# Splitting ScalarE's one-hot row work for the slot table into four quarters spread over the first two steps of a group, with new counts on its semaphores

A Trainium2 kernel in raw Bass, reviewed for correctness before it was run.

## The reference

~~~python
import numpy as np
import jax
import jax.numpy as jnp
def _softmax(x, axis=-1):
    return jax.nn.softmax(x, axis=axis)
def _gelu(x):
    return jax.nn.gelu(x, approximate=True)
def _silu(x):
    return jax.nn.silu(x)
def _sigmoid(x):
    return jax.nn.sigmoid(x)
def _layernorm(x, axis=-1, eps=1e-05):
    m = jnp.mean(x, axis=axis, keepdims=True)
    v = jnp.var(x, axis=axis, keepdims=True)
    return (x - m) / jnp.sqrt(v + eps)
def _scatter_add(tgt, idx, src, axis=0):
    return tgt.at[idx].add(src)
def _segment_sum(src, seg, n):
    return jax.ops.segment_sum(src, seg, n)
kernel_name = 'mk_flamingo_gated_d1_seqx_r4_173103'
def setup_inputs(seed: int=0):
    np.random.seed(seed)
    _w = jnp.asarray
    def _rec_inputs():
        import jax
        import jax.numpy as jnp
        _rk = jax.random.key(seed)
        x = -0.0003929 + 0.9999 * jax.random.normal(jax.random.fold_in(_rk, 1), (32, 112, 256), jnp.float32)
        _lenS = 112 - jax.random.randint(jax.random.fold_in(_rk, 7), (32,), 0, max(1, 112 // 4) + 1, jnp.int32)
        _lenS2 = 375 - jax.random.randint(jax.random.fold_in(_rk, 8), (32,), 0, max(1, 375 // 4) + 1, jnp.int32)
        _ctx_1024P = jax.random.normal(jax.random.fold_in(_rk, 11), (32, 16, 256), jnp.float32)
        _ctx_1024c = jax.random.dirichlet(jax.random.fold_in(_rk, 511), 0.3 * jnp.ones((16,), jnp.float32), (32, 375))
        _ctx_1024t = jnp.einsum('bsk,bkd->bsd', _ctx_1024c, _ctx_1024P)
        _ctx_1024t = _ctx_1024t * jax.lax.rsqrt(jnp.mean(jnp.square(_ctx_1024t)) + 1e-12) * 0.953939
        ctx_1024 = 2.81802e-05 + 1.00001 * (_ctx_1024t + 0.3 * jax.random.normal(jax.random.fold_in(_rk, 611), (32, 375, 256), jnp.float32))
        _g = jax.random.normal(jax.random.fold_in(_rk, 9001), (2, 1), jnp.float32)
        _g = jnp.sign(_g) * jnp.maximum(jnp.abs(_g), 1.0) + (_g == 0) * 1.0
        g_xattn = _g[0]
        g_ffn = _g[1]
        return (x, ctx_1024, g_xattn, g_ffn)
    x, ctx_1024, g_xattn, g_ffn = _rec_inputs()
    def _L0_xattn_setup():
        import jax, jax.numpy as jnp
        import numpy as np
        DIM = 256
        SCALE_DIM = 4
        QK_DIM = DIM // SCALE_DIM
        B, S = (4, 1024)
        key = jax.random.key(seed)
        ks = jax.random.split(key, 8)
        std = 1.0 / np.sqrt(DIM)
        return {'q': jax.random.normal(ks[0], (B, S, DIM), jnp.float32), 'k': jax.random.normal(ks[1], (B, S, DIM), jnp.float32), 'v': jax.random.normal(ks[2], (B, S, DIM), jnp.float32), 'Wq': jax.random.normal(ks[3], (QK_DIM, DIM), jnp.float32) * std, 'bq': jnp.zeros((QK_DIM,), jnp.float32), 'Wk': jax.random.normal(ks[4], (QK_DIM, DIM), jnp.float32) * std, 'bk': jnp.zeros((QK_DIM,), jnp.float32), 'Wv': jax.random.normal(ks[5], (DIM, DIM), jnp.float32) * std, 'bv': jnp.zeros((DIM,), jnp.float32)}
    _L0_xattn_all = _L0_xattn_setup()
    _L0_xattn_in = {k: v for k, v in _L0_xattn_all.items() if k in ('Wq', 'bq', 'Wk', 'bk', 'Wv', 'bv')}
    del _L0_xattn_all
    def _L0_ffn_setup():
        import jax, jax.numpy as jnp
        import numpy as np
        TOP_K = 2
        CAPACITY = 1024
        EPS = 1e-06
        W_SCALE = 0.02
        def _rms(x, w):
            return x * jax.lax.rsqrt(jnp.mean(x * x, axis=-1, keepdims=True) + EPS) * w
        key = jax.random.key(seed)
        ks = jax.random.split(key, 8)
        B, S, H, F, E = (8, 1024, 256, 512, 8)
        F4 = F // 4
        return {'hidden_states': jax.random.normal(ks[0], (B, S, H), jnp.float32), 'Wr': jax.random.normal(ks[1], (H, E), jnp.float32) * W_SCALE, 'norm_w': jnp.ones((E, H), jnp.float32), 'Wg': jax.random.normal(ks[2], (E, H, F), jnp.float32) * W_SCALE, 'Wu': jax.random.normal(ks[3], (E, H, F), jnp.float32) * W_SCALE, 'Wd': jax.random.normal(ks[4], (E, F, H), jnp.float32) * W_SCALE, 'f_norm': jnp.ones((H,), jnp.float32), 'fWg': jax.random.normal(ks[5], (H, F4), jnp.float32) * W_SCALE, 'fWu': jax.random.normal(ks[6], (H, F4), jnp.float32) * W_SCALE, 'fWd': jax.random.normal(ks[7], (F4, H), jnp.float32) * W_SCALE}
    _L0_ffn_all = _L0_ffn_setup()
    _L0_ffn_in = {k: v for k, v in _L0_ffn_all.items() if k in ('Wr', 'norm_w', 'Wg', 'Wu', 'Wd', 'f_norm', 'fWg', 'fWu', 'fWd')}
    del _L0_ffn_all
    return {'x': x, 'ctx_1024': ctx_1024, 'g_xattn': g_xattn, 'g_ffn': g_ffn, 'L0_xattn_Wq': _L0_xattn_in['Wq'], 'L0_xattn_bq': _L0_xattn_in['bq'], 'L0_xattn_Wk': _L0_xattn_in['Wk'], 'L0_xattn_bk': _L0_xattn_in['bk'], 'L0_xattn_Wv': _L0_xattn_in['Wv'], 'L0_xattn_bv': _L0_xattn_in['bv'], 'L0_ffn_Wr': _L0_ffn_in['Wr'], 'L0_ffn_norm_w': _L0_ffn_in['norm_w'], 'L0_ffn_Wg': _L0_ffn_in['Wg'], 'L0_ffn_Wu': _L0_ffn_in['Wu'], 'L0_ffn_Wd': _L0_ffn_in['Wd'], 'L0_ffn_f_norm': _L0_ffn_in['f_norm'], 'L0_ffn_fWg': _L0_ffn_in['fWg'], 'L0_ffn_fWu': _L0_ffn_in['fWu'], 'L0_ffn_fWd': _L0_ffn_in['fWd']}
def reference(x, ctx_1024, g_xattn, g_ffn, L0_xattn_Wq, L0_xattn_bq, L0_xattn_Wk, L0_xattn_bk, L0_xattn_Wv, L0_xattn_bv, L0_ffn_Wr, L0_ffn_norm_w, L0_ffn_Wg, L0_ffn_Wu, L0_ffn_Wd, L0_ffn_f_norm, L0_ffn_fWg, L0_ffn_fWu, L0_ffn_fWd):
    import jax
    import jax.numpy as jnp
    def _L0_xattn_ref(q, k, v, Wq, bq, Wk, bk, Wv, bv):
        import jax, jax.numpy as jnp
        import numpy as np
        DIM = 256
        SCALE_DIM = 4
        QK_DIM = DIM // SCALE_DIM
        B, S = (4, 1024)
        scale = jnp.asarray(np.sqrt(QK_DIM), q.dtype)
        qp = jnp.einsum('bsd,ed->bse', q, Wq) + bq
        kp = jnp.einsum('bsd,ed->bse', k, Wk) + bk
        vp = jnp.einsum('bsd,ed->bse', v, Wv) + bv
        z = jnp.einsum('bqe,bke->bqk', qp, kp)
        z = jax.nn.sigmoid(z / scale)
        return jnp.einsum('bqk,bkd->bqd', z, vp)
    def _L0_ffn_ref(hidden_states, Wr, norm_w, Wg, Wu, Wd, f_norm, fWg, fWu, fWd):
        import jax, jax.numpy as jnp
        import numpy as np
        TOP_K = 2
        CAPACITY = 1024
        EPS = 1e-06
        W_SCALE = 0.02
        def _rms(x, w):
            return x * jax.lax.rsqrt(jnp.mean(x * x, axis=-1, keepdims=True) + EPS) * w
        B, S, H = hidden_states.shape
        E = Wr.shape[1]
        N = B * S
        x = hidden_states.reshape(N, H)
        probs = jax.nn.softmax(x @ Wr, axis=-1)
        w_topk, e_topk = jax.lax.top_k(probs, TOP_K)
        e_flat = e_topk.reshape(-1)
        oh = jax.nn.one_hot(e_flat, E, dtype=jnp.int32)
        pos = jnp.take_along_axis(jnp.cumsum(oh, axis=0) - 1, e_flat[:, None], axis=1)[:, 0]
        keep = pos < CAPACITY
        x_rep = jnp.repeat(x, TOP_K, axis=0)
        buf = jnp.zeros((E, CAPACITY, H), x.dtype).at[e_flat, pos].set(x_rep, mode='drop')
        h = _rms(buf, norm_w[:, None, :])
        gate = jax.nn.gelu(jnp.einsum('ech,ehf->ecf', h, Wg), approximate=False)
        up = jnp.einsum('ech,ehf->ecf', h, Wu)
        buf_out = jnp.einsum('ecf,efh->ech', gate * up, Wd) + buf
        exp_out = buf_out[e_flat, jnp.minimum(pos, CAPACITY - 1)]
        contrib = w_topk.reshape(-1)[:, None] * exp_out * keep[:, None].astype(x.dtype)
        combined = x + contrib.reshape(N, TOP_K, H).sum(axis=1)
        overflow = (~keep).reshape(N, TOP_K).any(axis=1)
        fh = _rms(x, f_norm)
        fout = jax.nn.gelu(fh @ fWg, approximate=False) * (fh @ fWu) @ fWd + x
        out = jnp.where(overflow[:, None], fout, combined)
        return out.reshape(B, S, H)
    x = x + jnp.tanh(g_xattn[0]) * _L0_xattn_ref(_layernorm(x, axis=-1), ctx_1024, ctx_1024, L0_xattn_Wq, L0_xattn_bq, L0_xattn_Wk, L0_xattn_bk, L0_xattn_Wv, L0_xattn_bv)
    x = x + jnp.tanh(g_ffn[0]) * _L0_ffn_ref(_layernorm(x, axis=-1), L0_ffn_Wr, L0_ffn_norm_w, L0_ffn_Wg, L0_ffn_Wu, L0_ffn_Wd, L0_ffn_f_norm, L0_ffn_fWg, L0_ffn_fWu, L0_ffn_fWd)
    return x
_drawn_inputs = setup_inputs
def setup_inputs(seed=0):
    import zlib
    import numpy as np
    out = dict(_drawn_inputs(seed))
    spreads = {'L0_xattn_bq': (0.0, 0.271),
     'L0_xattn_bk': (0.0, 0.1),
     'L0_xattn_bv': (0.0, 0.1),
     'L0_ffn_norm_w': (1.0, 0.6),
     'L0_ffn_f_norm': (1.0, 0.6)}
    factors = {'L0_ffn_Wr': 8.0,
     'L0_ffn_Wg': 8.0,
     'L0_ffn_Wu': 8.0,
     'L0_ffn_Wd': 8.0,
     'L0_ffn_fWg': 8.0,
     'L0_ffn_fWu': 8.0,
     'L0_ffn_fWd': 8.0}
    for name, (base, spread) in spreads.items():
        noise = np.random.default_rng([zlib.crc32(name.encode()), seed]).standard_normal(out[name].shape)
        drawn = base * np.exp(spread * noise) if base else spread * noise
        out[name] = jnp.asarray(drawn.astype(out[name].dtype))
    for name, factor in factors.items():
        out[name] = (out[name] * factor).astype(out[name].dtype)
    return out
~~~

## The kernel before

This version passed the check below.

Parts that the change does not touch are left out, as marked.

~~~python
import numpy as np
import concourse.bass as bass
from concourse import mybir
from contextlib import ExitStack
F32 = mybir.dt.float32
F32R = mybir.dt.float32r
I32 = mybir.dt.int32
U32 = mybir.dt.uint32
ALU = mybir.AluOpType
ACT = mybir.ActivationFunctionType
AX = mybir.AxisListType
B, S, H, C = 32, 112, 256, 375
KC = C // 3
QK = 64
E, F, FB = 8, 512, 128
E2 = E + 2
CAP = 1024
N = B * S
G = 4
UNIT = 256
COLS = E * CAP // 128
FCOLS = 32
TABLE = COLS + FCOLS
UNITS = 48
PAY = 272
W_FB, W_INV, W_NONE = H + E, H + E + 1, H + E + 2
DUMMY = UNIT
LN_EPS, RMS_EPS = 1e-5, 1e-6
# ... lines 29 to 59 left out
def build(nc, x, ctx_rows, g2, wqT, bq, wkT, bk, wvT, bv, wr, norms, wg, wu, wd, fwg, fwu, fwd, out):
    stack = ExitStack()
    with stack:
        def sb(name, shape, dt=F32):
            return stack.enter_context(nc.sbuf_tensor(name, shape, dt))
        def sem(name):
            return stack.enter_context(nc.semaphore(name))
        payload = nc.dram_tensor("payload", [N, PAY], F32).ap()
# ... lines 68 to 141 left out
        lc = sb("lc", [S, 2, G * 3])
        off = sb("off", [S, G * 3, 128])
        hot_lo = sb("hot_lo", [S, G * 3, 128], F32R)
        hot_col = sb("hot_col", [S, G * 3, TABLE], F32R)
        table = sb("table", [128, TABLE])
# ... lines 147 to 182 left out
        bank = [stack.enter_context(nc.psum_tensor(f"bank{i}", [128, 512], F32)) for i in range(8)]
# ... lines 184 to 189 left out
        r_tot = ps_s[:, 0:E + 2]
        names = ("const_in wts_in w_aff c_gp c_dve c_tanh dve_own act_own pool_own "
                 "st1 rs1_ok y_ok yT_ps c0_ps c1_ps yT_ok c0_ok c1_ok kp_ps qp_ps kp_ok qp_ok s_ps z_ok "
                 "av_ps av_ok o_ps x1_ok st2 rs3_ok h_ok base_ok zs_ok inv_ok inv_rd hT_ps hT_ok lg_ps lg_ok "
                 "top_ok ex_ok pos_ps pos_rd cnt2_ok pos2_ps pos2_rd wd_ok lc_ok hlo_ok hot_ok carried tab_ps tab_ok ext_out "
                 "tot_ps plan_ok rows_ok fill_out raw_gu raw_dn gu_hi gu_split wd_hi wd_split gT_ps gT_hi gT_ok wi_ok hw_ok yo_ok yo_free "
                 "dn_ps settled").split()
# ... lines 197 to 209 left out
        LAST = B // G - 1
        N_CONST = 8
        def groups(engine, body, between=None, before_tail=None, first=0, loop=(2, 7), last=LAST + 3):
# ... lines 213 to 220 left out
            for j in range(loop[1], last):
                body(j)
        def there(j, k, off):
            return not isinstance(j, int) or 0 <= G * j + k + off < B
        def group_there(j, off):
            return not isinstance(j, int) or 0 <= j + off <= LAST
        block = stack.enter_context(nc.Block())
        @block.sync
        def _(sp):
# ... lines 230 to 264 left out
            def steps(j):
                n = Counts(sp, j)
                for k in range(4):
# ... lines 268 to 272 left out
                    if there(j, k, -1):
# ... lines 274 to 278 left out
                        sp.dma_start(out[bass.ds(row, S), :], base[:, p, :]).then_inc(base_out[p], 16)
                    if k == 0 and group_there(j, -2):
                        n.wait(s["wd_ok"], 1, -1)
                        with nc.allow_non_contiguous_dma(reason="64 B of weights per token"):
# ... lines 283 to 344 left out
                        own.link(gp.tensor_scalar(arg3[:, p, 0:1], mv2[:, p, 1:2], 1.0 + RMS_EPS, RMS_EPS * LN_EPS, ALU.mult, ALU.add))
                        gp.tensor_tensor(rs3[:, p, 0:1], arg3[:, p, 0:1], exph[:], ALU.pow).then_inc(s["rs3_ok"], 1)
                        own.link(gp.tensor_scalar(arg3[:, p, 1:2], mv2[:, p, 1:2], 1.0, LN_EPS, ALU.mult, ALU.add))
                        own.link(gp.tensor_tensor(rs3[:, p, 1:2], arg3[:, p, 1:2], exph[:], ALU.pow))
                        n.wait(s["rs3_ok"], 4, k)
                        own.put(gp.tensor_tensor(rs3[:, p, 2:3], arg3[:, p, 0:1], rs3[:, p, 0:1], ALU.mult))
                        own.put(gp.tensor_tensor(ab[:, p, 2:3], mv2[:, p, 0:1], rs3[:, p, 1:2], ALU.mult))
                        own.link(gp.tensor_scalar(ab[:, p, 0:1], rs3[:, p, 1:2], tg[0:S, 1:2], 1.0, ALU.mult, ALU.add))
                        own.link(gp.tensor_scalar(ab[:, p, 1:2], ab[:, p, 2:3], tg[0:S, 1:2], -1.0, ALU.mult, ALU.mult))
                        n.wait(s["inv_rd"], 4, k - 2)
                        gp.tensor_tensor(inv_t[:, p, :], rs3[:, p, 1:2], rs3[:, p, 2:3], ALU.mult).then_inc(s["inv_ok"], 1)
                        n.wait(base_out[p], 32, 16 * ((k - 1) // 2))
                        settle(pool, s["settled"])
                        gp.tensor_scalar(base[:, p, :], x1[:, p, :], ab[:, p, 0:1], ab[:, p, 1:2], ALU.mult, ALU.add).then_inc(s["base_ok"], 1)
                own.restart()
            for t in range(2):
                pool.wait_ge(s["st1"], t + 1)
                own.link(gp.tensor_scalar(arg1[:, t, :], mv1[:, t, 1:2], 1.0, LN_EPS, ALU.mult, ALU.add))
                gp.tensor_tensor(rs1[:, t, :], arg1[:, t, :], exph[:], ALU.pow).then_inc(s["rs1_ok"], 1)
            own.restart()
            groups(pool, steps)
            pool.wait_ge(s["plan_ok"], 1)
            pool.wait_ge(s["ext_out"], 16 * (B // G))
            pool.wait_ge(s["fill_out"], 16)
            for p in range(2):
                pool.wait_ge(h_out[p], 16 * B // 2)
                pool.wait_ge(base_out[p], 16 * B // 2)
            pool.wait_ge(s["rows_ok"], 1)
            def gather(u, col):
                own.put(gp.tensor_copy(sidx_u[:, bass.ds(u, 1), :].rearrange("p o c -> p (o c)"), sidx[:, bass.ds(col, 2)]))
                own.link(gp.tensor_copy(gidx_now[:], gidx[:, bass.ds(col, 2)]))
                for i in range(2):
                    gp.indirect_dma_start(out=hg[:, i, :], out_offset=None, in_=payload,
                                          in_offset=bass.IndirectOffsetOnAxis(ap=gidx_now[:, i:i + 1], axis=0)).then_inc(hg_in[i], 16)
            def ahead(u, parity):
                col = pool.value_load(ucol[0:1, bass.ds(u + 1, 1)], min_val=0, max_val=TABLE - 2)
                pool.wait_ge(s["wi_ok"], pool.snap(u + 1))
                settle(pool, s["settled"])
                gp.tensor_tensor(hw[:, bass.ds(parity * 2, 2), :], hg[:, :, 0:H], wi_next[:].unsqueeze(2).to_broadcast([128, 2, H]),
                                 ALU.mult).then_inc(s["hw_ok"], 1)
                pool.wait_ge(s["hw_ok"], pool.snap(u + 1))
                pool.wait_ge(s["gT_ps"], pool.snap(u + 1))
                gather(u + 1, col)
            def scatter(u):
                pool.wait_ge(s["yo_ok"], pool.snap(u + 2))
                own.link(gp.tensor_copy(sidx_now[:], sidx_u[:, bass.ds(u, 1), :].rearrange("p o c -> p (o c)")))
                for i in range(2):
                    gp.indirect_dma_start(out=out, out_offset=bass.IndirectOffsetOnAxis(ap=sidx_now[:, i:i + 1], axis=0),
                                          in_=yo[:, i, :], in_offset=None, compute_op=ALU.add).then_inc(added[i], 16)
            n_units = pool.value_load(cum_i[0:1, E + 1:E + 2], min_val=E + 1, max_val=UNITS - 3)
            col0 = pool.value_load(ucol[0:1, 0:1], min_val=0, max_val=TABLE - 2)
            gather(0, col0)
            own.restart()
            ahead(0, 0)
            ahead(1, 1)
            own.restart()
            with pool.Fori(1, n_units) as g:
                scatter(g - 1)
                ahead(g + 1, pool.snap((g + 1) & 1))
                g16 = pool.snap(g * 16)
                for i in range(2):
                    pool.wait_ge(added[i], g16)
                pool.sem_inc(s["yo_free"], 1)
                own.restart()
            scatter(n_units - 1)
            for i in range(2):
                pool.wait_ge(added[i], pool.snap(n_units * 16))
                pool.wait_ge(hg_in[i], pool.snap(n_units * 16 + 32))
        @block.scalar
        def _(act_e):
            sc = nc.scalar
            act_e.wait_ge(s["const_in"], 16 * N_CONST)
            sc.activation(tg[:], gates[:], ACT.Tanh).then_inc(s["c_tanh"], 1)
            act_e.wait_ge(s["c_tanh"], 1)
            sc.activation(wv_sb[:], wv_sb[:], ACT.Copy, scale=tg[:, 0:1]).then_inc(s["c_tanh"], 1)
            sc.activation(bv_sb[:], bv_sb[:], ACT.Copy, scale=tg[0:KC, 0:1]).then_inc(s["c_tanh"], 1)
            def head(n, k, off):
                c = k + off + 1
                n.wait(s["c0_ps"], 4, c)
                sc.activation(ctxT[:, 0, :], ps_c0[:, 0:C], ACT.Copy).then_inc(s["c0_ok"], 1)
                n.wait(s["c1_ps"], 4, c)
                sc.activation(ctxT[:, 1, :], ps_c1[:, 0:C], ACT.Copy).then_inc(s["c1_ok"], 1)
                n.wait(s["yT_ps"], 4, c)
                sc.activation(yT[:], ps_q[:, 0:2 * S].rearrange("p (k q) -> p k q", k=2), ACT.Copy).then_inc(s["yT_ok"], 1)
            def proj(n, k, off):
                c = k + off + 1
                n.wait(s["kp_ps"], 4, c)
                sc.activation(kpT[:], ps_k[0:QK, 0:C], ACT.Identity, bias=bk_sb[:]).then_inc(s["kp_ok"], 1)
                n.wait(s["qp_ps"], 4, c)
                sc.activation(qpT[:], ps_q[0:QK, 2 * S:3 * S], ACT.Identity, bias=bq_sb[:]).then_inc(s["qp_ok"], 1)
            def hot_rows(n, half):
                part = 3 * G // 2
                n.wait(s["lc_ok"], 1, -1)
                n.wait(s["tab_ps"], 1, -2)
                for i in range(half * part, (half + 1) * part):
                    last = sc.activation(off[:, i, :], iota_f[0:S, :], ACT.Abs, scale=-1.0, bias=lc[:, 0, i:i + 1])
                last.then_inc(s["act_own"], 1)
                n.wait(s["act_own"], 2, half - 3)
                sc.activation(hot_lo[:, half * part:(half + 1) * part, :], off[:, half * part:(half + 1) * part, :],
                              ACT.Relu, scale=-1.0, bias=ones[0:S, 0:1]).then_inc(s["hlo_ok"], 1)
            def steps(j):
                n = Counts(act_e, j)
                for k in range(4):
                    if there(j, k, 0):
                        n.wait(s["s_ps"], 4, k + 1)
                        n.wait(s["zs_ok"], 4, k - 1)
                        sc.activation(z_sb[:, k % 2], ps_s[0:KC, 0:3 * S].rearrange("p (c q) -> p c q", c=3),
                                      ACT.Sigmoid, scale=1.0 / float(np.sqrt(QK))).then_inc(s["z_ok"], 1)
                    if there(j, k, -2):
                        n.wait(s["hT_ps"], 4, k - 1)
                        sc.activation(hT[:], ps_v[:, 2 * S:4 * S].rearrange("p (k q) -> p k q", k=2), ACT.Copy).then_inc(s["hT_ok"], 1)
                    if k == 2 and group_there(j, -1):
                        n.wait(s["top_ok"], 1, 0)
                        sc.activation(sg[:, 0, :], expo[:], ACT.Sigmoid)
                        sc.activation(sg[:, 1, :], expo[:], ACT.Sigmoid, scale=-1.0).then_inc(s["ex_ok"], 1)
                    if k == 0 and group_there(j, -2):
                        hot_rows(n, 0)
                    if there(j, k, 0):
                        n.wait(s["av_ps"], 4, k + 1)
                        sc.activation(avT[:], ps_v[:, 0:2 * S].rearrange("p (k q) -> p k q", k=2), ACT.Copy).then_inc(s["av_ok"], 1)
                    if there(j, k, 1):
                        proj(n, k, 1)
                    if there(j, k, 2):
                        head(n, k, 2)
                    if k == 0 and group_there(j, -2):
                        hot_rows(n, 1)
            n = Counts(act_e, 0)
            head(n, -2, 2)
            proj(n, -1, 1)
            head(n, -1, 2)
            def split_gate_up(q, count):
                act_e.wait_ge(s["raw_gu"], count(48))
                for k in range(2):
                    sc.activation(wg_sb[q][:, 0, k, :], raw_g[:, k, :], ACT.Copy, scale=raw_n[:, k:k + 1])
                    last = sc.activation(wu_sb[q][:, 0, k, :], raw_u[:, k, :], ACT.Copy, scale=raw_n[:, k:k + 1])
                last.then_inc(s["gu_hi"], 1)
            def split_down(q, count):
                act_e.wait_ge(s["raw_dn"], count(16))
                sc.activation(wd_sb[q][:, 0], raw_d[:], ACT.Copy).then_inc(s["wd_hi"], 1)
            def split_first():
                split_gate_up(0, lambda m: m)
                split_down(0, lambda m: m)
            groups(act_e, steps, between=split_first)
            act_e.wait_ge(s["plan_ok"], 1)
            def next_hT(u1):
                act_e.wait_ge(s["gT_ps"], u1)
                sc.activation(hgT[:, 0, :], bank[0][:], ACT.Copy).then_inc(s["gT_hi"], 1)
            def unit(g, ft):
                g1 = act_e.snap(g + 1)
                def upper(f):
                    act_e.wait_ge(prod_ok[f], g1)
                    sc.activation(act[:, 0, f, :], prod[:, f, :], ACT.Copy).then_inc(hi_ok[f], 1)
                for f in range(ft):
                    act_e.wait_ge(gate_ps[f], g1)
                    sc.activation(gel[:, f, :], bank[1 + f % 2][:, 0:UNIT], ACT.Gelu).then_inc(gel_ok[f], 1)
                    if f > 0:
                        upper(f - 1)
                upper(ft - 1)
                next_hT(act_e.snap(g + 2))
            next_hT(1)
            with act_e.Fori(0, E // 2) as i2:
                for q in range(2):
                    lo = act_e.value_load(cum_i[0:1, bass.ds(i2 * 2 + q, 1)], min_val=0, max_val=UNITS - 3)
                    hi = act_e.value_load(cum_i[0:1, bass.ds(i2 * 2 + (q + 1), 1)], min_val=1, max_val=UNITS - 3)
                    count = lambda m: act_e.snap(i2 * (2 * m) + (q + 2) * m)
                    act_e.wait_ge(s["dn_ps"], act_e.snap(lo + 1))
                    split_gate_up(1 - q, count)
                    with act_e.Fori(lo, hi) as g:
                        unit(g, 4)
                    split_down(1 - q, count)
            lo = act_e.value_load(cum_i[0:1, E:E + 1], min_val=E, max_val=UNITS - 3)
            hi = act_e.value_load(cum_i[0:1, E + 1:E + 2], min_val=E + 1, max_val=UNITS - 3)
            with act_e.Fori(lo, hi) as g:
                unit(g, 1)
        @block.vector
        def _(dve):
            own = Chain(dve, s["dve_own"])
            v = nc.vector
            dve.sem_inc(s["yo_ok"], 1)
            dve.wait_ge(s["c_gp"], 1)
            own.put(v.tensor_copy(before_r[:], before[:]))
            own.put(v.tensor_copy(ones_r[:], ones[0:S, :]))
            own.put(v.tensor_copy(ids[:], ids_i[:]))
            own.put(v.tensor_copy(dummy_f[:], dummy_i[:]))
            own.link(v.tensor_copy(iota_f[:], iota_i[:]))
            own.put(v.tensor_scalar(rev8[:], iota_f[0:S, 0:E], -1.0, float(E), ALU.mult, ALU.add))
            dve.wait_ge(s["c_tanh"], 3)
            own.put(v.tensor_copy(extra[:, :, E:E + 1], tg[0:S, 1:2].unsqueeze(1).to_broadcast([S, G, 1])))
            own.wait()
            dve.sem_inc(s["c_dve"], 1)
            def stats1(n, k, off):
                slot, p = (k + off) % 4, (k + off) % 2
                n.wait(x_in[slot], 16, 16 * ((k + off) // 4 + 1))
                own.link(v.bn_stats(stat1[:, p, :], x_sb[:, slot, :]))
                v.bn_aggr(mv1[:, p, :], stat1[:, p, :]).then_inc(s["st1"], 1)
            def normal1(n, k, off):
                slot, p = (k + off) % 4, (k + off) % 2
                n.wait(s["rs1_ok"], 4, k + off + 1)
                n.wait(s["yT_ps"], 4, k + off - 1)
                v.tensor_scalar(y_sb[:, p, :], x_sb[:, slot, :], mv1[:, p, 0:1], rs1[:, p, :],
                                ALU.subtract, ALU.mult).then_inc(s["y_ok"], 1)
            def top2():
                rev = rev8[:].unsqueeze(1).to_broadcast([S, G, E])
                own.link(v.tensor_reduce(out=m12[:, 0, :], in_=logit[:], axis=AX.X, op=ALU.max))
                src = logit
                for i in range(2):
                    mx = m12[:, i, :].unsqueeze(2).to_broadcast([S, G, E])
                    own.link(v.tensor_tensor(eq[:], src[:], mx, ALU.is_equal))
                    own.link(v.tensor_tensor(eq[:], eq[:], rev, ALU.mult))
                    own.link(v.tensor_reduce(out=mi3[:, :, i], in_=eq[:], axis=AX.X, op=ALU.max))
                    own.link(v.tensor_tensor(oh[:, :, i, :], rev, mi3[:, :, i:i + 1].to_broadcast([S, G, E]), ALU.is_equal))
                    if i == 0:
                        own.link(v.scalar_tensor_tensor(rest[:], oh[:, :, 0, :], -1e30, logit[:], ALU.mult, ALU.add))
                        own.link(v.tensor_reduce(out=m12[:, 1, :], in_=rest[:], axis=AX.X, op=ALU.max))
                        src = rest
                own.link(v.tensor_tensor(rest[:], logit[:], m12[:, 0, :].unsqueeze(2).to_broadcast([S, G, E]), ALU.subtract))
# ... lines 561 to 589 left out
            def weights(n):
# ... lines 591 to 598 left out
                v.tensor_tensor(extra[:, :, 0:E], wnum[:], den[:, 0, :].unsqueeze(2).to_broadcast([S, G, E]),
                                ALU.mult).then_inc(s["wd_ok"], 1)
            def hots(n, part):
                for i in part:
                    ins = v.tensor_scalar(hot_col[:, i, :], iota_f[0:S, 0:TABLE], lc[:, 1, i:i + 1], ids[:, i // 3:i // 3 + 1],
                                          ALU.is_equal, ALU.mult)
# ... lines 605 to 613 left out
            def steps(j):
                n = Counts(dve, j)
                tail = isinstance(j, int) and j > LAST
                for k in range(4):
                    if there(j, k, 2):
                        stats1(n, k, 2)
                    if there(j, k, -1):
# ... lines 621 to 626 left out
                        v.bn_aggr(mv2[:, p, :], stat2[:, p, :]).then_inc(s["st2"], 1)
                        if k == 0 and tail:
                            n.wait(s["lc_ok"], 1, -1)
                            next_ids(n)
                            hots(n, range(0, 4))
                    if k == 1 and group_there(j, -2) and not tail:
                        add_table(n)
                    if k == 2 and group_there(j, -1):
                        one_pos(n, r_pos, "pos_ps", "pos_rd", pos[:])
                        overflow(n)
                    if k == 3 and group_there(j, -1):
                        n.wait(s["pos2_ps"], 1, 0)
                        own.put(v.tensor_copy(cpos[:, :, 2:3], r_pos2[:, :, E:E + 1]))
# ... lines 640 to 642 left out
                    if there(j, k, -1):
                        n.wait(s["rs3_ok"], 4, k)
                        n.wait(h_out[p], 32, 16 * ((k - 1) // 2))
                        v.tensor_scalar(h_sb[:, p, :], x1[:, p, :], mv2[:, p, 0:1], rs3[:, p, 0:1],
                                        ALU.subtract, ALU.mult).then_inc(s["h_ok"], 1)
                    if k == 2 and group_there(j, -1):
                        carry_on(carry, cnt, E, None, n)
                    if k == 3 and group_there(j, -1):
                        slots(n)
                        carry_on(carry2, cnt2, E2, None, n)
# ... lines 653 to 657 left out
                        weights(n)
                    if k == 0 and group_there(j, -2) and not tail:
                        n.wait(s["lc_ok"], 1, -1)
                        next_ids(n)
                        hots(n, range(3 * G))
                    if there(j, k, -2):
# ... lines 664 to 667 left out
                        v.tensor_copy(logit[:, (k - 2) % 4, :], r_logit).then_inc(s["lg_ok"], 1)
                        if k == 0 and tail:
                            hots(n, range(4, 3 * G))
                    if k == 1 and group_there(j, -1):
                        n.wait(s["lg_ok"], 4, k - 1)
                        n.wait(s["inv_rd"], 4, k - 1)
# ... lines 674 to 738 left out
                dve.wait_ge(s["gT_hi"], u1)
                v.tensor_tensor(hgT[:, 1, :], bank[0][:], hgT[:, 0, :].bitcast(F32), ALU.subtract).then_inc(s["gT_ok"], 1)
            def unit(g, ft):
                g1 = dve.snap(g + 1)
                g2 = dve.snap(g + 2)
                def product(f):
                    dve.wait_ge(gel_ok[f], g1)
                    dve.wait_ge(up_ps[f], g1)
                    v.tensor_tensor(prod[:, f, :], gel[:, f, :], bank[3 + f % 2][:, 0:UNIT], ALU.mult).then_inc(prod_ok[f], 1)
                def lower(f):
                    dve.wait_ge(hi_ok[f], g1)
                    v.tensor_tensor(act[:, 1, f, :], prod[:, f, :], act[:, 0, f, :].bitcast(F32), ALU.subtract).then_inc(act_ok[f], 1)
                for f in range(ft):
                    product(f)
                    if f > 0:
                        lower(f - 1)
                    if f == min(2, ft - 1):
                        weights_of(g + 1, dve.snap(g * 16 + 32))
                lower(ft - 1)
                next_hT(g2)
                dve.wait_ge(s["yo_free"], g1)
                dve.wait_ge(s["hw_ok"], g1)
                dve.wait_ge(s["dn_ps"], g2)
                par = dve.snap(g & 1)
                for i in range(2):
                    ins = v.scalar_tensor_tensor(yo[:, i, :], bank[5 + i][:, 0:H], w_now[:, i:i + 1],
                                                 hw[:, bass.ds(par * 2 + i, 1), :].rearrange("p o d -> p (o d)"), ALU.mult, ALU.add)
                    if i == 0:
                        own.put(ins)
                        own.wait()
                ins.then_inc(s["yo_ok"], 1)
                dve.wait_ge(s["yo_ok"], g2)
                own.put(v.tensor_copy(w_now[:], w_next[:]))
                own.restart()
            weights_of(0, 16)
            own.link(v.tensor_copy(w_now[:], w_next[:]))
            own.restart()
            next_hT(1)
            with dve.Fori(0, E // 2) as i2:
                for q in range(2):
                    lo = dve.value_load(cum_i[0:1, bass.ds(i2 * 2 + q, 1)], min_val=0, max_val=UNITS - 3)
                    hi = dve.value_load(cum_i[0:1, bass.ds(i2 * 2 + (q + 1), 1)], min_val=1, max_val=UNITS - 3)
                    count = dve.snap(i2 * 2 + (q + 2))
                    split_gate_up(1 - q, count)
                    own.restart()
                    with dve.Fori(lo, hi) as g:
                        unit(g, 4)
                    split_down(1 - q, count)
            lo = dve.value_load(cum_i[0:1, E:E + 1], min_val=E, max_val=UNITS - 3)
            hi = dve.value_load(cum_i[0:1, E + 1:E + 2], min_val=E + 1, max_val=UNITS - 3)
            with dve.Fori(lo, hi) as g:
                unit(g, 1)
        @block.tensor
        def _(pe):
            t = nc.tensor
            def mm(o, l, r, first, last):
                return t.matmul(o, l, r, start=first, stop=last)
            def transposes(n, k, off):
                slot, p, c = (k + off) % 4, (k + off) % 2, k + off + 1
                n.wait(ctx_in[slot], 32, 32 * ((k + off) // 4 + 1))
                for h, bk_ in enumerate((ps_c0, ps_c1)):
                    n.wait(s[f"c{h}_ok"], 4, c - 1)
                    for i in range(3):
                        last = t.transpose(bk_[:, i * KC:(i + 1) * KC], ctx_sb[:, slot, i, h * 128:(h + 1) * 128], ident[0:KC, 0:KC])
                    last.then_inc(s[f"c{h}_ps"], 1)
                n.wait(s["y_ok"], 4, c)
                n.wait(s["qp_ok"], 4, c - 1)
                for h in range(2):
                    last = t.transpose(ps_q[:, h * S:(h + 1) * S], y_sb[:, p, h * 128:(h + 1) * 128], ident[0:S, 0:S])
                last.then_inc(s["yT_ps"], 1)
            def projections(n, k, off):
                c = k + off + 1
                n.wait(s["c0_ok"], 4, c)
                n.wait(s["c1_ok"], 4, c)
                n.wait(s["kp_ok"], 4, c - 1)
                for h in range(2):
                    last = mm(ps_k[0:QK, 0:C], wk_sb[:, h, :], ctxT[:, h, :], h == 0, h == 1)
                last.then_inc(s["kp_ps"], 1)
                n.wait(s["yT_ok"], 4, c)
                for h in range(2):
                    last = mm(ps_q[0:QK, 2 * S:3 * S], wq_sb[:, h, :], yT[:, h, :], h == 0, h == 1)
                last.then_inc(s["qp_ps"], 1)
            def ranks(n, dst, counts, total, n_e, ok, ps):
                n.wait(s[ok], 1, 0)
                mm(dst, before_r[:], counts[:], True, False)
                for i in range(G - 1):
                    mm(dst[:, i + 1:G, :], ones_r[:, 0:S], counts[:, i, :].unsqueeze(1).to_broadcast([S, G - 1 - i, n_e]), False, False)
                mm(dst, ones_r[:, 0:S], total[:, 0:n_e].unsqueeze(1).to_broadcast([S, G, n_e]), False, True).then_inc(s[ps], 1)
            def table_part(n):
                n.wait(s["hot_ok"], 1, -1)
                n.wait(s["hlo_ok"], 2, -2)
                for i in range(3 * G):
                    last = mm(r_tab, hot_lo[:, i, :], hot_col[:, i, :], i == 0, i == 3 * G - 1)
                last.then_inc(s["tab_ps"], 1)
            def steps(j):
                n = Counts(pe, j)
                tail = isinstance(j, int) and j == LAST + 1
                for k in range(4):
                    if there(j, k, 0):
                        n.wait(s["kp_ok"], 4, k + 1)
                        n.wait(s["qp_ok"], 4, k + 1)
                        n.wait(s["z_ok"], 4, k)
                        for i in range(3):
                            last = mm(ps_s[0:KC, i * S:(i + 1) * S], kpT[:, i * KC:(i + 1) * KC], qpT[:], True, True)
                        last.then_inc(s["s_ps"], 1)
                    if there(j, k, -2):
                        p = k % 2
                        n.wait(s["h_ok"], 4, k - 1)
                        n.wait(s["av_ok"], 4, k if there(j, k, -1) else k - 1)
                        for h in range(2):
                            last = t.transpose(ps_v[:, (2 + h) * S:(3 + h) * S], h_sb[:, p, h * 128:(h + 1) * 128], ident[0:S, 0:S])
                        last.then_inc(s["hT_ps"], 1)
                    if there(j, k, -1):
                        p = (k - 1) % 2
                        n.wait(s["av_ok"], 4, k)
                        n.wait(s["x1_ok"], 4, k - 1)
                        for h in range(2):
                            mm(ps_o[0:S, 0:H], avT[:, h, :], wv_sb[:, h, :], h == 0, False)
                        n.wait(s["zs_ok"], 4, k)
                        mm(ps_o[0:S, 0:H], zs[:], bv_sb[:], False, True).then_inc(s["o_ps"], 1)
                    if there(j, k, 0):
                        slot = k % 4
                        n.wait(s["z_ok"], 4, k + 1)
                        n.wait(s["hT_ok"], 4, k - 1)
                        for h in range(2):
                            for i in range(3):
                                last = mm(ps_v[:, h * S:(h + 1) * S], ctx_sb[:, slot, i, h * 128:(h + 1) * 128],
                                          z_sb[:, k % 2, i, :], i == 0, i == 2)
                        last.then_inc(s["av_ps"], 1)
                    if k > 0 and group_there(j, -2 if k == 1 else -1):
                        n.wait(s["lg_ok"], 4, min(k - 2, B - 4 * j) if isinstance(j, int) else k - 2)
                    if k == 1 and group_there(j, -2) and not tail:
                        table_part(n)
                    if k == 2 and group_there(j, -1):
                        ranks(n, r_pos, cnt, carry, E, "top_ok", "pos_ps")
                    if k == 3 and group_there(j, -1):
                        ranks(n, r_pos2, cnt2, carry2, E2, "cnt2_ok", "pos2_ps")
                        if tail:
                            pe.wait_ge(s["carried"], 1)
                            mm(r_tot[:, 0:E + 1], ones[0:S, :], carry2[:, 0:E + 1].bitcast(F32), True, True).then_inc(s["tot_ps"], 1)
                    if there(j, k, 1):
                        projections(n, k, 1)
                    if there(j, k, -2):
                        n.wait(s["hT_ok"], 4, k - 1)
                        n.wait(s["lg_ok"], 4, k - 2)
                        if k == 1 and group_there(j, -2) and not tail:
                            n.wait(s["tab_ok"], 1, -1)
                        if k == 2 and group_there(j, -1):
                            n.wait(s["pos_rd"], 1, 0)
                        if k == 3 and group_there(j, -1):
                            n.wait(s["pos2_rd"], 1, 0)
                        for h in range(2):
                            last = mm(r_logit, hT[:, h, :], wr_sb[:, h, :], h == 0, h == 1)
                        last.then_inc(s["lg_ps"], 1)
                    if tail and k == 1:
                        pe.wait_ge(s["lg_ok"], B)
                        table_part(n)
                        pe.wait_ge(s["tab_ok"], LAST)
                    if there(j, k, 2):
                        transposes(n, k, 2)
            pe.wait_ge(s["c_dve"], 1)
            pe.wait_ge(s["c_tanh"], 3)
            n = Counts(pe, 0)
            transposes(n, -2, 2)
            projections(n, -1, 1)
            transposes(n, -1, 2)
            groups(pe, steps)
            pe.wait_ge(s["plan_ok"], 1)
            def next_hT(u16):
                for i in range(2):
                    pe.wait_ge(hg_in[i], u16)
                    for h in range(2):
                        last = t.transpose(bank[0][:, h * UNIT + i * 128:h * UNIT + (i + 1) * 128],
                                           hg[:, i, h * 128:(h + 1) * 128], ident[:])
                last.then_inc(s["gT_ps"], 1)
            def unit(g, e1, ft, q):
                g1 = pe.snap(g + 1)
                parts = ((0, 0), (0, 1), (1, 0))
                pe.wait_ge(s["gT_ok"], g1)
                for f in range(ft):
                    for w, bk_, done, read in ((wg_sb[q], bank[1 + f % 2], gate_ps[f], gel_ok), (wu_sb[q], bank[3 + f % 2], up_ps[f], prod_ok)):
                        if f >= 2:
                            pe.wait_ge(read[f - 2], g1)
                        for h in range(2):
                            for a, b in parts:
                                last = mm(bk_[:, 0:UNIT], w[:, a, h, f * 128:(f + 1) * 128], hgT[:, b, h * UNIT:(h + 1) * UNIT],
                                          h == 0 and (a, b) == (0, 0), h == 1 and (a, b) == (1, 0))
                        last.then_inc(done, 1)
                pe.wait_ge(s["yo_ok"], g1)
                pe.wait_ge(s["wd_split"], e1)
                for f in range(ft):
                    pe.wait_ge(act_ok[f], g1)
                    for i in range(2):
                        for a, b in parts:
                            last = mm(bank[5 + i][:, 0:H], act[:, a, f, i * 128:(i + 1) * 128], wd_sb[q][:, b, f, :],
                                      f == 0 and (a, b) == (0, 0), f == ft - 1 and (a, b) == (1, 0))
                    if f == ft - 1:
                        last.then_inc(s["dn_ps"], 1)
# ... lines 937 to 954 left out
def kernel(**inputs):
# ... lines 956 to 974 left out
    args = [nc.dram_tensor(k, v.shape, mybir.dt.from_np(v.dtype), kind="ExternalInput").ap() for k, v in arrays.items()]
    out = nc.dram_tensor("out", [N + DUMMY, H], F32, kind="ExternalOutput").ap()
# ... lines 977 to 980 left out
~~~

## The change

ScalarE builds the row one-hots (`hot_lo`) of a group in two blocks of six, both in step k = 0, and each block delays the attention evacuations queued behind it. The change cuts the work into four blocks of three. Three are placed ahead of the `avT`, `proj` and `head` evacuations of k = 0, one before each, and the fourth goes into k = 1, just before the tensor engine needs it. The self-wait on `act_own` and the table matmul's wait on `hlo_ok` are recounted from two to four increments per group.

~~~diff
--- before.py
+++ after.py
@@ -431,17 +431,17 @@
                 n.wait(s["kp_ps"], 4, c)
                 sc.activation(kpT[:], ps_k[0:QK, 0:C], ACT.Identity, bias=bk_sb[:]).then_inc(s["kp_ok"], 1)
                 n.wait(s["qp_ps"], 4, c)
                 sc.activation(qpT[:], ps_q[0:QK, 2 * S:3 * S], ACT.Identity, bias=bq_sb[:]).then_inc(s["qp_ok"], 1)
-            def hot_rows(n, half):
-                part = 3 * G // 2
+            def hot_rows(n, part):
+                size = 3
                 n.wait(s["lc_ok"], 1, -1)
                 n.wait(s["tab_ps"], 1, -2)
-                for i in range(half * part, (half + 1) * part):
+                for i in range(part * size, (part + 1) * size):
                     last = sc.activation(off[:, i, :], iota_f[0:S, :], ACT.Abs, scale=-1.0, bias=lc[:, 0, i:i + 1])
                 last.then_inc(s["act_own"], 1)
-                n.wait(s["act_own"], 2, half - 3)
-                sc.activation(hot_lo[:, half * part:(half + 1) * part, :], off[:, half * part:(half + 1) * part, :],
+                n.wait(s["act_own"], 4, part - 7)
+                sc.activation(hot_lo[:, part * size:(part + 1) * size, :], off[:, part * size:(part + 1) * size, :],
                               ACT.Relu, scale=-1.0, bias=ones[0:S, 0:1]).then_inc(s["hlo_ok"], 1)
             def steps(j):
                 n = Counts(act_e, j)
                 for k in range(4):
@@ -456,19 +456,21 @@
                     if k == 2 and group_there(j, -1):
                         n.wait(s["top_ok"], 1, 0)
                         sc.activation(sg[:, 0, :], expo[:], ACT.Sigmoid)
                         sc.activation(sg[:, 1, :], expo[:], ACT.Sigmoid, scale=-1.0).then_inc(s["ex_ok"], 1)
-                    if k == 0 and group_there(j, -2):
-                        hot_rows(n, 0)
+                    if k < 2 and group_there(j, -2):
+                        hot_rows(n, 3 * k)
                     if there(j, k, 0):
                         n.wait(s["av_ps"], 4, k + 1)
                         sc.activation(avT[:], ps_v[:, 0:2 * S].rearrange("p (k q) -> p k q", k=2), ACT.Copy).then_inc(s["av_ok"], 1)
+                    if k == 0 and group_there(j, -2):
+                        hot_rows(n, 1)
                     if there(j, k, 1):
                         proj(n, k, 1)
+                    if k == 0 and group_there(j, -2):
+                        hot_rows(n, 2)
                     if there(j, k, 2):
                         head(n, k, 2)
-                    if k == 0 and group_there(j, -2):
-                        hot_rows(n, 1)
             n = Counts(act_e, 0)
             head(n, -2, 2)
             proj(n, -1, 1)
             head(n, -1, 2)
@@ -825,9 +827,9 @@
                     mm(dst[:, i + 1:G, :], ones_r[:, 0:S], counts[:, i, :].unsqueeze(1).to_broadcast([S, G - 1 - i, n_e]), False, False)
                 mm(dst, ones_r[:, 0:S], total[:, 0:n_e].unsqueeze(1).to_broadcast([S, G, n_e]), False, True).then_inc(s[ps], 1)
             def table_part(n):
                 n.wait(s["hot_ok"], 1, -1)
-                n.wait(s["hlo_ok"], 2, -2)
+                n.wait(s["hlo_ok"], 4, -4)
                 for i in range(3 * G):
                     last = mm(r_tab, hot_lo[:, i, :], hot_col[:, i, :], i == 0, i == 3 * G - 1)
                 last.then_inc(s["tab_ps"], 1)
             def steps(j):
~~~

## The check

The check is the build for the chip, then a run in the instruction-level simulator with its race detector on. The run must end, and the outputs must be finite and agree with the reference within bounds. The ways it can end:

A. it passes
B. a data race: two accesses to the same memory (SBUF, PSUM or DRAM) that nothing orders, a PSUM bank conflict among them
C. a semaphore race: a wait that different increments can meet, or an increment or clear that is not ordered with a wait and can change what the wait sees
D. deadlock or hang: instructions wait on each other for ever, whether the build finds the cycle, the simulator stops, or the run times out
E. NaN or inf turns up in an output or on the way
F. wrong values: finite, but they differ from the reference by more than the check allows
G. a read of memory that was never written or still holds another tile's data, or an access out of bounds
H. the build refuses the kernel: no space, an operand or instruction that the hardware rules do not allow, or a check of the builder such as low-precision accumulation
I. the chip stops the program with an error

## The review, before the run

`Counts` is not shown. Every visible use fits `n.wait(sem, m, a)` meaning sem >= m*j + a, with group j-2 handled at step j.

**Order and coverage of the parts.** `if k < 2 ...: hot_rows(n, 3 * k)` gives part 0 at k = 0 and part 3 at k = 1. Parts 1 and 2 come later in k = 0, so ScalarE issues 0, 1, 2, 3. With `size = 3` they cover rows 0-2, 3-5, 6-8 and 9-11, which is all of `3 * G` = 12, without overlap.

**`act_own`.** Only `hot_rows` increments it, four times per group. The wait is 4j + part - 7: at j = 2 it asks for 1, 2, 3, 4, and at j = 9 for 29 to 32. Each value is exactly the increment of the Abs just issued, so the Relu's read of `off` stays guarded. Program order alone would not be a safe guard.

**`hlo_ok`.** There are four increments per group, and `table_part` waits for 4j - 4.
- j = 2 waits for 4.
- The tail, j = 8, waits for 28 after seven groups.
- j = 9 waits for 32 after eight groups.

ScalarE cannot run ahead: the next group's parts wait `tab_ps` >= j - 2, which follows the matmuls of the group before. No early increment can meet the wait.

**Reuse of `hot_lo` and `off`.** All four parts keep `n.wait(s["tab_ps"], 1, -2)`. That count is reached only after PE read `hot_lo` for group j-3. PE had first waited for all four Relus of that group, so the old reads of `off` are also complete.

**`lc`.** ScalarE now reads it until k = 1 of step j. By its call site, the vector engine rewrites it in `slots(n)` at k = 3, after `add_table(n)` at k = 1. PE's `n.wait(s["tab_ok"], 1, -1)` shows that `add_table` consumes the same group's table. So the chain is Abs, Relu, `hlo_ok`, table matmul, `tab_ps`, `add_table`, `slots`. In the tail, PE's `tab_ok` >= LAST at k = 1 places `add_table` before the rank reads.

**Deadlock from the later part 3.** PE's `table_part` at k = 1 needs ScalarE past that step's `z_sb` and `hT` evacuations. PE already waits for both before it gets there: `z_ok` >= 4j+2 and `hT_ok` >= 4j ahead of the `av` matmuls. The inputs of those evacuations, `s_ps` and `hT_ps`, are issued earlier in PE's k = 1. `zs_ok` >= 4j is weaker than the 4j+1 that PE's `o` matmul already waits for. Part 3 stands before ScalarE's `av_ps` wait and, apart from the `act_own` wait on its own Abs, takes only `lc_ok` and `tab_ps`, both already met at part 0. No cycle appears.

**Tail.** At j = 8 the attention branches vanish, but the hot-row conditions stand alone, so all four parts run. Part 3 follows the `hT` copy of batch item 31, and PE needs that copy's `hT_ok` = 32 for the last logits before its tail `table_part`. At j = 9 only hot rows remain, needing `lc_ok` >= 8 and `tab_ps` >= 7, which step 8 provides.

**Inherited ordering.** Part 0 keeps its place and waits, and part 2, whose rows 6-8 now come before `head`, repeats the `lc_ok` and `tab_ps` waits. The last `hlo_ok` increment comes later than before, so what PE learns from it is stronger. `hot_rows` touches no PSUM, so bank traffic has no new pair.

**Numerics and build.** The same Abs and Relu formulas run over the same elements, and `hot_lo` keeps its dtype. The loop gains a few register-valued wait counts (4j-7 to 4j-4 in place of 2j-3 and 2j-2), a small addition.

**Least trusted place.** The left-out vector code deserves the least trust. A wait on `hlo_ok` there, still counted two per group, would now be met too early. The `tab_ps` chain makes such a wait unnecessary, and nothing shown suggests one.

Chances: A 93%, B 2%, C 1%, D 2%, E 0.3%, F 0.7%, G 0.3%, H 0.5%, I 0.2%.

Forecast: A

## The result

The version passed the check.

## Which parts matter

Each of these was run through the same check:

- the change without its part at lines 435 to 443 (from `def hot_rows(n, half):`) of the kernel before: was refused by the build ("IndexError: index 12 for dimension 1 is out of range [0, 12) for [112, 12, 128]. Note bass does not support negative indexing. /   line 489, in _: groups(act_e, steps, between=split_first) /   line 218, in groups: body(j)")
- the change without its part at lines 460 to 461 (from `if k == 0 and group_there(j, -2):`) of the kernel before: deadlocked ("DeadlockException: Deadlock detected! / simulate(): machine quiescent with 32 timeline(s) still parked — deadlock: /   core 0 I-1388: parked on SemWait { wait: SyncWait { sync_type: semaphore, id: 118, ant_name: Some("kp_ps"), wait_mode: sem_ge_reg, wait_value: None, wait_reg: Some("Activation_tmp_1372") }, receive_overhead_ns: 8 }")
- the change without its part at lines 829 to 829 (from `n.wait(s["hlo_ok"], 2, -2)`) of the kernel before: failed with a data race ("RaceCondition: Single-core race (core 0) / WRITE(hot_lo) without proper synchronization with prior op READ(hot_lo) which is PE instruction #295, but this WRITE is only synchronized with PE instructions through #276. / Prior Instruction I-3513 :  PE Matmult out=[dt.float32@bank7_set+128:[[512, 128], [1, 96]]] in=[dt.float32r@hot_col_set+864:[[1152, 112], [1, 96]], dt.float32r@hot_lo_set+1152:[[1536, 112], [1, 128]]] start_tensor_calc=False stop_tensor_calc=False tile_size=(128, 128) tile_position=(0, 0) ")

## Why

The change holds because the new cut, the placement of the parts and the two recounted waits agree on four parts per group. Three runs with a part left out show that three of these pieces are needed.

**The cut.** With `size = 3`, the calls with part 0, 1, 2 and 3 cover rows 0 to 11 once each. Without the new function body, the old `part = 3 * G // 2` gives blocks of six, so a call with 2 asks for row 12. The build refused that with "index 12 for dimension 1 is out of range [0, 12)".

**All four parts issued.** `if k < 2 and group_there(j, -2): hot_rows(n, 3 * k)` issues part 0 at k = 0 and part 3 at k = 1. With the old `k == 0` condition and `hot_rows(n, 0)` kept there, part 3 never runs and a group gives only three increments of `hlo_ok`.

The code then explains the deadlock. At k = 1, PE issues the `av` matmuls, then `table_part`, then `projections(n, k, 1)`. ScalarE at k = 1 evacuates `z_sb`, `hT` and `avT`, then enters `proj(n, k, 1)`.

At j = 2, `table_part` waits for `hlo_ok` 4*2-4 = 4 and only 3 ever come. PE stops there, before the projections, and ScalarE waits for the `kp_ps` that those projections would raise. The tool names ScalarE parked on `kp_ps`. That PE stands in `table_part`, and that the trip is j = 2, is read from the code.

**Reader after writer on `hot_lo`.** `n.wait(s["hlo_ok"], 4, -4)` asks for 4 at j = 2 and 8 at j = 3, the full count of the groups so far. The old `2, -2` asks for 2 and 4. The first is met after part 1, and the second by the previous group alone.

That run failed with a race on `hot_lo`. The matmul named reads `hot_lo_set+1152`, and 1152 / 128 = 9, which is the first row of part 3. A matmul had read this row although a write of it was not ordered with the read.

The report calls the write the later access. This is what a part-3 Relu does when PE did not wait for it. The trip is not given.

**Writer after reader.** Every part keeps `n.wait(s["tab_ps"], 1, -2)`. That count is raised by the last table matmul of the previous group, so no Relu overwrites rows still being read. The passing run, with the race detector on, reported nothing here. Dropping this wait from the later parts was not run.

**`off` on ScalarE.** `n.wait(s["act_own"], 4, part - 7)` asks for 1 to 4 at j = 2 and 5 to 8 at j = 3. Each is the count after the Abs block just issued. The old `2, half - 3` would ask for only 3 to 6 at j = 3, so the Relu would not wait for its own Abs. That slip was not run separately.

**`lc` until k = 1.** Part 3 reads `lc` later than any part did before. It precedes that group's table matmul through `hlo_ok`, and the vector engine, by the call site, rewrites `lc` in `slots(n)` at k = 3. The bodies of `slots` and `add_table`, with their waits, are among the lines left out. The pass settles only the outcome.

**Not settled.** The exact positions of parts 1 and 2 were not varied. No run shows whether the spreading saves time.

## On a chip

A simulator pass leaves open whether the split saves time on the chip, since it adds two Relu instructions per group. The Trainium skill's page "ScalarE: Activation LUTs" gives each ACTIVATE a fixed cost of about 280 ns with a pointer bias, apart from its elements. The change also doubles the `act_own` and `hlo_ok` increments, and "VectorE: DVE Perf Modes" in the Trainium skill warns of a trn2 deadlock under dense completion increments from several engines; no run shown bears on whether this kernel comes near it.

## The review in hindsight

The forecast was right. The deciding step was counting `hlo_ok` and `act_own` in numbers: "j = 2 waits for 4" and "at j = 2 it asks for 1, 2, 3, 4". The third run left out confirms that the `hlo_ok` recount carries the safety of `hot_lo`.

The deadlock section was also well aimed. It placed part 3 before ScalarE's `av_ps` wait and checked that nothing ScalarE must pass to reach part 3 needs PE to be beyond `table_part`. The run without part 3 blocked around that same pair of engines: ScalarE on `kp_ps` in `proj`, by the tool, and PE before its projections, by the code.

The check of the four calls against 12 rows closed the indexing question, and the refused build shows what a mismatch costs. The doubt kept for a left-out wait on `hlo_ok` was fair and did not materialise. No real flaw stands out.

## What to carry to other kernels

When work that raises a semaphore is cut into more pieces, recompute every wait on that semaphore as multiplier and offset, and evaluate it for the first two trips. A stale smaller multiplier can be met by an earlier trip and guard nothing, while one missing piece leaves the count short and can stop the engines. Check too that the pieces cover the index range exactly and that each is issued before the consumer's place in the code, counting the work that the consumer holds up behind its wait.
